# A change to a kernel

A Trainium2 kernel in Tile for eight cores. Each change is traced through the code before it is run; then its result is given, and at the end why.

## The inputs

From the reference program:

~~~python
kernel_name = 'mk_flamingo_gated_d2_seqx_r4_644b22'
~~~

The reference program's inputs, by name, type and shape, before any split over the cores:

~~~text
x: bfloat16 [8, 256, 256]
ctx_1024: bfloat16 [8, 77, 256]
g_xattn: bfloat16 [2]
g_ffn: bfloat16 [2]
L0_xattn_Wq: bfloat16 [256, 256]
L0_xattn_Wkv: bfloat16 [512, 256]
L0_xattn_Wout: bfloat16 [256, 256]
L0_xattn_bout: bfloat16 [256]
L0_ffn_w1: bfloat16 [8, 256, 704]
L0_ffn_w3: bfloat16 [8, 256, 704]
L0_ffn_w2: bfloat16 [8, 704, 256]
L1_xattn_W_q: bfloat16 [256, 256]
L1_xattn_b_q: bfloat16 [256]
L1_xattn_W_k: bfloat16 [256, 256]
L1_xattn_b_k: bfloat16 [256]
L1_xattn_W_v: bfloat16 [256, 256]
L1_xattn_b_v: bfloat16 [256]
L1_xattn_W_o: bfloat16 [256, 256]
L1_xattn_b_o: bfloat16 [256]
L1_ffn_ln_g: bfloat16 [256]
L1_ffn_ln_b: bfloat16 [256]
L1_ffn_Wr: bfloat16 [256, 7]
L1_ffn_W1: bfloat16 [7, 256, 1024]
L1_ffn_W3: bfloat16 [7, 256, 1024]
L1_ffn_W2: bfloat16 [7, 1024, 256]
L1_ffn_W1s: bfloat16 [256, 1024]
L1_ffn_W3s: bfloat16 [256, 1024]
L1_ffn_W2s: bfloat16 [1024, 256]
~~~

## The kernel

This version passes the check below.

~~~python
import numpy as np
import ml_dtypes
import concourse.bass as bass
import concourse.tile as tile
from concourse import mybir
BF = mybir.dt.bfloat16
F16 = mybir.dt.float16
F32 = mybir.dt.float32
ACT = mybir.ActivationFunctionType
ALU = mybir.AluOpType
AX = mybir.AxisListType
GROUPS = [list(range(8))]
EPS = 1e-5
CAP = 732
def input_shard_spec():
    c8 = ("core_a", "core_b", "hbm")
    return {
        "x": (None, c8, None),
        "L0_ffn_w1": (c8, None, None),
        "L0_ffn_w3": (c8, None, None),
        "L0_ffn_w2": (c8, None, None),
    }
def _consts():
    p = np.arange(128)
    ident = np.eye(128)
    blk = p // 32
    same = (blk[:, None] == blk[None, :]).astype(np.float64)
    tri = same * (p[:, None] < p[None, :])
    less = (blk[:, None] < blk[None, :]).astype(np.float64)
    cb = np.concatenate([ident, tri, same, 1.0 - same, less], axis=1).astype(ml_dtypes.bfloat16)
    ob = np.zeros((128, 8, 77))
    for g in range(8):
        ob[g, g, :] = -1.0
    iota = np.tile(np.arange(128), (128, 1))
    cb = np.concatenate([cb, ob.reshape(128, 616).astype(ml_dtypes.bfloat16), iota.astype(ml_dtypes.bfloat16)], axis=1)
    cf = np.zeros((128, 300), np.float32)
    for q in range(2):
        cf[:, q] = ((p // 16) % 2 == q)
        cf[:, 2 + q] = ((p // 32) % 2 == q)
    cf[:, 4] = -0.5
    cf[:, 5] = -0.5
    for g in range(4):
        cf[:, 6 + g] = (p // 32 == g)
    cf[:, 12:140] = np.eye(128)
    cf[p, 140 + (p // 64) * 32 + p % 32] = 1.0
    cf[:, 268:275] = 128.0 * np.arange(7)
    jr = np.arange(16)
    cf[:, 276:292] = 256 * (jr % 8)[None, :] + 2 * p[:, None] + (jr // 8)[None, :]
    return cb, cf
def kernel(tc, ins, outs):
    nc = tc.nc
    out = outs[0]
    V, S, T, G, SY = nc.vector, nc.scalar, nc.tensor, nc.gpsimd, nc.sync
    cb_np, cf_np = _consts()
    cb_d = nc.inline_tensor(cb_np, name="cb_tab")
    cf_d = nc.inline_tensor(cf_np, name="cf_tab")
    ids_d = nc.inline_tensor(np.arange(8, dtype=np.float32), name="ids_tab")
    with tc.sbuf_pool(name="sb", bufs=1) as sb, tc.psum_pool(name="ps", bufs=1) as pp:
        def st(shape, dt, name, bufs=1, tag=None):
            return sb.tile(shape, dt, name=name, tag=tag or name, bufs=bufs)
        def pa(name):
            return pp.tile([128, 2, 512], F32, name=name, tag="A", bufs=2)
        NB = {"m": 1, "av": 2, "pt": 1}
        def pb(name, dt=F32, tag="m"):
            return pp.tile([128, 512] if dt == F32 else [128, 1024], dt, name=name, tag=tag, bufs=NB[tag])
        cb = st([128, 1384], BF, "cb")
        cf = st([128, 300], F32, "cf")
        xb = st([128, 2, 256], BF, "xb")
        ctx = st([128, 5, 256], BF, "ctx")
        Wn = {}
        def ldw(name, rows, eng=SY):
            t = st([128, rows // 128, 256], BF, "ld_" + name)
            eng.dma_start(out=t[:], in_=ins[name].rearrange("(n p) d -> p n d", p=128))
            Wn[name] = t
        cfl = ins["ctx_1024"].rearrange("b k d -> (b k) d")
        warm = st([1, 2], F32, "warm")
        V.memset(warm[:], 0.0)
        SY.dma_start(out=xb[:, 0, :], in_=ins["x"][0:4].rearrange("b s d -> (b s) d"))
        S.dma_start(out=cb[:], in_=cb_d[:, :])
        SY.dma_start(out=ctx[:, 0:4, :], in_=cfl[0:512, :].rearrange("(n p) d -> p n d", p=128))
        ldw("L0_xattn_Wkv", 512, S)
        S.activation(warm[:, 1:2], warm[:, 0:1], ACT.Exp)
        SY.dma_start(out=ctx[0:104, 4, :], in_=cfl[512:616, :])
        SY.dma_start(out=cf[:], in_=cf_d[:, :])
        ldw("L0_xattn_Wq", 256)
        SY.dma_start(out=xb[:, 1, :], in_=ins["x"][4:8].rearrange("b s d -> (b s) d"))
        gt = st([128, 4], BF, "gt")
        SY.dma_start(out=gt[:, 0:2], in_=ins["g_xattn"][:].unsqueeze(0).to_broadcast([128, 2]))
        SY.dma_start(out=gt[:, 2:4], in_=ins["g_ffn"][:].unsqueeze(0).to_broadcast([128, 2]))
        brow = st([1, 2, 256], BF, "brow")
        SY.dma_start(out=brow[:, 0, :], in_=ins["L0_xattn_bout"][:].unsqueeze(0))
        SY.dma_start(out=brow[:, 1, :], in_=ins["L1_xattn_b_o"][:].unsqueeze(0))
        ldw("L0_xattn_Wout", 256)
        w1 = st([128, 2, 704], BF, "w1")
        w3 = st([128, 2, 704], BF, "w3")
        w2 = st([128, 6, 256], BF, "w2")
        SY.dma_start(out=w1[:], in_=ins["L0_ffn_w1"][0].rearrange("(k p) f -> p k f", p=128))
        SY.dma_start(out=w3[:], in_=ins["L0_ffn_w3"][0].rearrange("(k p) f -> p k f", p=128))
        SY.dma_start(out=w2[:, 0:5, :], in_=ins["L0_ffn_w2"][0, 0:640, :].rearrange("(n p) d -> p n d", p=128))
        SY.dma_start(out=w2[0:64, 5, :], in_=ins["L0_ffn_w2"][0, 640:704, :])
        for nm in ("L1_xattn_W_k", "L1_xattn_W_v", "L1_xattn_W_q", "L1_xattn_W_o"):
            ldw(nm, 256)
        bqk = st([1, 512], BF, "bqk")
        SY.dma_start(out=bqk[:, 0:256], in_=ins["L1_xattn_b_q"][:].unsqueeze(0))
        SY.dma_start(out=bqk[:, 256:512], in_=ins["L1_xattn_b_k"][:].unsqueeze(0))
        bcol = st([128, 4], BF, "bcol")
        with nc.allow_non_contiguous_dma(reason="bias columns"):
            for i, nm in enumerate(("L1_ffn_ln_g", "L1_ffn_ln_b")):
                SY.dma_start(out=bcol[:, 2 * i:2 * i + 2], in_=ins[nm].rearrange("(h p) -> p h", p=128))
            bvc = st([128, 2], BF, "bvc")
            SY.dma_start(out=bvc[:], in_=ins["L1_xattn_b_v"].rearrange("(h p) -> p h", p=128))
            wr = st([128, 2, 7], BF, "wr")
            SY.dma_start(out=wr[:], in_=ins["L1_ffn_Wr"].rearrange("(k p) e -> p k e", p=128))
        pid = nc.sync.partition_id()
        eix = st([128, 1], F32, "eix")
        SY.dma_start(out=eix[:], in_=ids_d[bass.ds(pid, 1)].unsqueeze(0).to_broadcast([128, 1]))
        W1 = st([128, 2, 1024], BF, "W1")
        W3 = st([128, 2, 1024], BF, "W3")
        W2 = st([128, 8, 256], BF, "W2")
        W1s = st([128, 2, 1024], BF, "W1s")
        W3s = st([128, 2, 1024], BF, "W3s")
        W2s = st([128, 8, 256], BF, "W2s")
        e7 = nc.s_assert_within(pid - pid // 7, 0, 6)
        SY.dma_start(out=W1s[:], in_=ins["L1_ffn_W1s"].rearrange("(k p) f -> p k f", p=128))
        SY.dma_start(out=W3s[:], in_=ins["L1_ffn_W3s"].rearrange("(k p) f -> p k f", p=128))
        SY.dma_start(out=W2s[:], in_=ins["L1_ffn_W2s"].rearrange("(n p) d -> p n d", p=128))
        SY.dma_start(out=W1[:], in_=ins["L1_ffn_W1"][bass.ds(e7, 1)].rearrange("o (k p) f -> p (o k) f", p=128))
        SY.dma_start(out=W3[:], in_=ins["L1_ffn_W3"][bass.ds(e7, 1)].rearrange("o (k p) f -> p (o k) f", p=128))
        SY.dma_start(out=W2[:], in_=ins["L1_ffn_W2"][bass.ds(e7, 1)].rearrange("o (n p) d -> p (o n) d", p=128))
        zall = nc.dram_tensor("zall", [8, 128, 512], BF, kind="Internal")
        yd = nc.dram_tensor("yd", [8, 128, 512], BF, kind="Internal")
        zer = st([128, 512], BF, "zer")
        V.memset(zer[:].bitcast(F32), 0.0)
        SY.dma_start(out=yd[:, :, :].rearrange("r p c -> p r c"), in_=zer[:].unsqueeze(1).to_broadcast([128, 8, 512]))
        ctxT = st([128, 2, 640], BF, "ctxT")
        G.memset(ctxT[:], 0.0)
        onesr = st([1, 512], BF, "onesr")
        G.memset(onesr[:], 1.0)
        def vtiles(l):
            r = [st([77, 8, 16, 17], BF, f"V{q}{l}") for q in "hl"]
            G.memset(r[0][:, :, :, 16:17], 1.0)
            G.memset(r[1][:, :, :, 16:17], 0.0)
            return r
        def ktiles(l):
            r = [[st([128, 2, 4, 4, 80], BF, f"K{q}{l}{n}") for q in "hl"] for n in range(2)]
            for n in range(2):
                for t in r[n]:
                    G.memset(t[:].rearrange("p h g b k -> p (h g b k)").bitcast(F32), 0.0)
            return r
        Kt0 = ktiles(0)
        Vt0 = vtiles(0)
        ident = cb[:, 0:128]
        identf = cf[:, 12:140]
        ident16 = st([128, 128], F16, "ident16")
        V.tensor_copy(ident16[:], ident)
        nones = cb[0:8, 640:1256]
        tg = st([128, 6], F32, "tg")
        S.activation(tg[:, 0:4], gt[:], ACT.Tanh)
        V.tensor_scalar(tg[:, 4:5], tg[:, 2:3], scalar1=0.5, scalar2=None, op0=ALU.mult)
        bcf = st([128, 4], F32, "bcf")
        def wT(name):
            t = Wn[name]
            rows = t.shape[1] * 128
            o = st([128, 2, rows], BF, "T_" + name)
            for h in range(rows // 256):
                ps = pb("wt", BF, "pt")
                psv = ps[:].rearrange("p (k o) -> p k o", k=2)
                for k in range(2):
                    for oo in range(2):
                        T.transpose(psv[:, k, oo * 128:(oo + 1) * 128], t[:, 2 * h + oo, k * 128:(k + 1) * 128], ident)
                (V.tensor_copy if h == 0 else S.copy)(o[:, :, h * 256:(h + 1) * 256], psv[:, :, 0:256])
            return o
        def ctx_tr():
            for k in range(2):
                ps = pb("ct", BF, "av")
                for n in range(5):
                    w = 128 if n < 4 else 104
                    T.transpose(ps[:, n * 128:n * 128 + w], ctx[0:w, n, k * 128:(k + 1) * 128], cb[0:w, 0:w])
                dst = ctxT[:, k, :].rearrange("p (b t) -> p b t", t=80)[:, :, 0:77]
                (S.copy if k else V.tensor_copy)(dst, ps[:, 0:616].rearrange("p (b t) -> p b t", t=77))
        def make_k(l, n, WkT, Kt):
            Kh, Kl = Kt[n]
            for half in range(2):
                ps = pb("kk", F32, "av")
                for k in range(2):
                    T.matmul(ps[:, 0:320], lhsT=WkT[:, k, half * 128:(half + 1) * 128],
                             rhs=ctxT[:, k, n * 320:(n + 1) * 320], start=(k == 0), stop=(k == 1 and l == 0))
                if l == 1:
                    T.matmul(ps[:, 0:320], lhsT=bqk[0:1, 256 + half * 128:256 + (half + 1) * 128], rhs=onesr[0:1, 0:320],
                             start=False, stop=True)
                kh = st([128, 320], BF, "kh", bufs=2)
                kl = st([128, 320], BF, "kl", bufs=2)
                S.copy(kh[:], ps[:, 0:320])
                V.tensor_sub(kl[:], ps[:, 0:320], kh[:])
                for g in range(4):
                    for src, dst, q in ((kh, Kh, 0), (kl, Kl, 1)):
                        r = slice(32 * g, 32 * g + 32)
                        dd = dst[r, half, g, :, :].rearrange("p b k -> p (b k)")
                        if q == 0 and g >= 2:
                            S.copy(dd, src[r, :])
                        elif q == 1 and g == 3:
                            G.tensor_copy(dd, src[r, :])
                        else:
                            V.tensor_copy(dd, src[r, :])
            return Kh, Kl
        def make_v(n, Vt, WvT, voff):
            for b in range(4 * n, 4 * n + 4):
                ps = pb("vv", F32, "av")
                for k in range(2):
                    T.matmul(ps[0:77, 0:256], lhsT=ctxT[:, k, b * 80:b * 80 + 77],
                             rhs=WvT[:, k, voff:voff + 256], start=(k == 0), stop=(k == 1))
                pv = ps[0:77, 0:256].rearrange("p (h d) -> p h d", h=16)
                S.copy(Vt[0][:, b, :, 0:16], pv)
                V.tensor_sub(Vt[1][:, b, :, 0:16], pv, Vt[0][:, b, :, 0:16])
        def stats(xin, nm):
            bs = st([128, 6], F32, "bs", bufs=2)
            mv = st([128, 2], F32, "mv", bufs=2)
            V.bn_stats(bs[:], xin)
            V.bn_aggr(mv[:], bs[:])
            return mv
        def rstd(vap, e0=EPS, mul=1.0):
            r = st([128, 1], F32, "rs", bufs=2)
            if mul == 1.0:
                V.tensor_scalar(r[:], vap, scalar1=e0, scalar2=None, op0=ALU.add)
            else:
                V.tensor_scalar(r[:], vap, scalar1=mul, scalar2=e0, op0=ALU.mult, op1=ALU.add)
            G.tensor_tensor(r[:], r[:], cf[:, 4:5], op=ALU.pow)
            return r
        def ln_t(xin, nm):
            mv = stats(xin, nm)
            r = rstd(mv[:, 1:2])
            xn = st([128, 256], F32, "xn", bufs=2)
            V.tensor_scalar(xn[:], xin, scalar1=mv[:, 0:1], scalar2=r[:], op0=ALU.subtract, op1=ALU.mult)
            xh = st([128, 2, 128], BF, "xh", bufs=2)
            xl = st([128, 2, 128], BF, "xl", bufs=2)
            ps = pb("xt")
            psv = ps[:, 0:256].rearrange("p (k t) -> p k t", k=2)
            for k in range(2):
                T.transpose(psv[:, k, :], xn[:, k * 128:(k + 1) * 128], identf)
            S.copy(xh[:], psv)
            V.tensor_sub(xl[:], psv, xh[:])
            return xh, xl
        def qproj(l, j, xhl, WqT):
            psq = pb("q", F32, "av")
            qh = st([128, 2, 4, 2, 32], BF, "qh", bufs=2)
            ql = st([128, 2, 4, 2, 32], BF, "ql", bufs=2)
            for half in range(2):
                o = psq[:, half * 128:(half + 1) * 128]
                for ti, xt in enumerate(xhl):
                    for k in range(2):
                        T.matmul(o, lhsT=WqT[:, k, half * 128:(half + 1) * 128], rhs=xt[:, k, :],
                                 start=(ti == 0 and k == 0), stop=(ti == 1 and k == 1 and l == 0))
                if l == 1:
                    T.matmul(o, lhsT=bqk[0:1, half * 128:(half + 1) * 128], rhs=onesr[0:1, 0:128], start=False, stop=True)
            for half in range(2):
                src = psq[:, half * 128:(half + 1) * 128].rearrange("p (b s) -> p b s", b=4)
                for par in range(2):
                    S.activation(qh[:, half, :, par, :], src, ACT.Copy, scale=cf[:, par:par + 1])
                    V.scalar_tensor_tensor(ql[:, half, :, par, :], src, cf[:, par:par + 1], qh[:, half, :, par, :],
                                           op0=ALU.mult, op1=ALU.subtract)
            return qh, ql
        def S1(c):
            i = c["i"]
            qh, ql = c["q"]
            Kh, Kl = c["K"]
            sc = c["sc"] = pa("sc")
            for half in range(2):
                for ti, (qq, kk) in enumerate(((qh, Kh), (ql, Kh), (qh, Kl))):
                    for bb in range(2):
                        b = (2 * i + bb) % 4
                        T.matmul(sc[64 * bb:64 * bb + 64, half, 0:308],
                                 lhsT=qq[:, half, b, :, :].rearrange("p a s -> p (a s)"),
                                 rhs=kk[:, half, :, b, 0:77], start=(ti == 0), stop=(ti == 2))
            scv = sc[:, :, 0:308].rearrange("p h (g k) -> p h g k", g=4)
            mx = c["mx"] = st([128, 8], BF, "mx", bufs=2)
            V.tensor_reduce(mx[:].rearrange("p (h g) -> p h g", h=2), scv, axis=AX.X, op=ALU.max)
        def S2(c):
            sc = c["sc"]
            mt = pb("mt", BF)[0:8, 0:128]
            T.transpose(mt, c["mx"][:], ident)
            mts = st([8, 128], BF, "mts", bufs=2)
            S.copy(mts[:], mt)
            for half in range(2):
                T.matmul(sc[:, half, 0:308], lhsT=mts[:], rhs=nones[:, half * 308:(half + 1) * 308], start=False, stop=True,
                         skip_group_check=True)
            pr = c["pr"] = st([128, 8, 77], F16, "pr", bufs=2)
            S.activation(pr[:].rearrange("p (h g) k -> p h (g k)", h=2), sc[:, :, 0:308], ACT.Exp, scale=0.25)
        def S3(c):
            pr = c["pr"]
            pt = pb("pt", F16, "pt")
            for pi in range(8):
                T.transpose(pt[0:77, pi * 128:(pi + 1) * 128], pr[:, pi, :], ident16[:])
            pts = c["pts"] = st([77, 8, 128], F16, "pts", bufs=2)
            ptv = pt[0:77, :].rearrange("p (g x) -> p g x", g=8)
            S.copy(pts[:, 0:4, :], ptv[:, 0:4, :])
            V.tensor_copy(pts[:, 4:8, :], ptv[:, 4:8, :])
        def S4(c):
            i, pts, Vx = c["i"], c["pts"], c["V"]
            av = c["av"] = pb("av", F32, "av")
            for pi in range(8):
                for ti in range(2):
                    for bb in range(2):
                        T.matmul(av[64 * bb:64 * bb + 64, pi * 34:(pi + 1) * 34], lhsT=pts[:, pi, 64 * bb:64 * bb + 64],
                                 rhs=Vx[ti][:, 2 * i + bb, 2 * pi:2 * pi + 2, :].rearrange("p a d -> p (a d)"), start=(ti == 0), stop=(ti == 1))
            avv = av[:, 0:272].rearrange("p (g a d) -> p g a d", g=8, a=2)
            ri = st([128, 8], F32, "ri", bufs=2)
            V.reciprocal(ri[:], avv[:, :, 0, 16])
            rm = st([128, 8, 2], F32, "rm", bufs=2)
            V.tensor_tensor(rm[:], ri[:].unsqueeze(2).to_broadcast([128, 8, 2]),
                            cf[:, 2:4].unsqueeze(1).to_broadcast([128, 8, 2]), op=ALU.mult)
            on = c["on"] = st([128, 8, 2, 16], F32, "on", bufs=2)
            V.tensor_tensor(on[:], avv[:, :, :, 0:16], rm[:].unsqueeze(3).to_broadcast([128, 8, 2, 16]), op=ALU.mult)
        def S5(c):
            i, av, (oh, ol) = c["i"], c["av"], c["o"]
            onf = c["on"][:].rearrange("p g a d -> p (g a d)")
            for half in range(2):
                T.matmul(av[:, 272 + half * 64:272 + (half + 1) * 64], lhsT=onf[:, half * 128:(half + 1) * 128], rhs=cf[:, 140:204],
                         start=True, stop=True)
            o0 = 64 * (i % 2)
            otv = av[:, 272:400].rearrange("p (h t) -> p h t", h=2)
            S.copy(oh[:, :, o0:o0 + 64], otv)
            V.tensor_sub(ol[:, :, o0:o0 + 64], otv, oh[:, :, o0:o0 + 64])
        def attn_pairs(q0, K, Vx, make_q1, proj_j):
            os_ = [otiles(), otiles()]
            C = [dict(i=i, K=K[i // 2], V=Vx, o=os_[i // 2]) for i in range(4)]
            C[0]["q"] = C[1]["q"] = q0
            S1(C[0]); S1(C[1])
            S2(C[0]); S2(C[1])
            C[2]["q"] = C[3]["q"] = make_q1()
            S3(C[0]); S1(C[2]); S4(C[0]); S3(C[1]); S2(C[2]); S5(C[0]); S1(C[3])
            S4(C[1]); S3(C[2]); S2(C[3]); S5(C[1]); proj_j(0, *os_[0]); S4(C[2]); S3(C[3]); S5(C[2]); S4(C[3]); S5(C[3])
            proj_j(1, *os_[1])
        def proj(j, oh, ol, WoT, bias_row, tgcol, xin, xout):
            po = pb("po")
            first = True
            for osrc in (oh, ol):
                for half in range(2):
                    T.matmul(po[:, 0:256], lhsT=osrc[:, half, :], rhs=WoT[:, half, :], start=first, stop=False)
                    first = False
            T.matmul(po[:, 0:256], lhsT=onesr[0:1, 0:128], rhs=bias_row, start=False, stop=True)
            V.scalar_tensor_tensor(xout, po[:, 0:256], tgcol, xin, op0=ALU.mult, op1=ALU.add)
        def otiles():
            return (st([128, 2, 128], BF, "oh", bufs=2), st([128, 2, 128], BF, "ol", bufs=2))
        def xtile(nm):
            return [st([128, 256], F32, f"{nm}{j}") for j in range(2)]
        x1 = xtile("x1")
        ctx_tr()
        xa = ln_t(xb[:, 0, :], "a0")
        WkvT = wT("L0_xattn_Wkv")
        WqT0 = wT("L0_xattn_Wq")
        q0 = qproj(0, 0, xa, WqT0)
        K0 = [make_k(0, 0, WkvT, Kt0)]
        make_v(0, Vt0, WkvT, 256)
        q1 = qproj(0, 1, ln_t(xb[:, 1, :], "a0"), WqT0)
        K0.append(make_k(0, 1, WkvT, Kt0))
        make_v(1, Vt0, WkvT, 256)
        WoT0 = wT("L0_xattn_Wout")
        attn_pairs(q0, K0, Vt0, lambda: q1,
                   lambda j, oh, ol: proj(j, oh, ol, WoT0, brow[0:1, 0, :], tg[:, 0:1], xb[:, j, :], x1[j][:]))
        x2 = xtile("x2")
        def ffn0(j):
            xhl = ln_t(x1[j][:], "f0")
            h0 = [st([128, 6, 128], BF, f"h0{q}", bufs=2) for q in "hl"]
            for fs, nf in ((0, 4), (4, 2)):
                gu = pa("gu")
                for fi in range(nf):
                    f = fs + fi
                    m = 128 if f < 5 else 64
                    for wi, w in ((0, w1), (1, w3)):
                        for ti in range(2):
                            for k in range(2):
                                T.matmul(gu[0:m, wi, fi * 128:(fi + 1) * 128], lhsT=w[:, k, f * 128:f * 128 + m], rhs=xhl[ti][:, k, :],
                                         start=(k == 0 and ti == 0), stop=(k == 1 and ti == 1))
                sg = st([128, 512], F32, "sgf", bufs=2)
                hf = st([128, 512], F32, "hf", bufs=2)
                for (m, a, b) in (((128, 0, 512),) if nf == 4 else ((128, 0, 128), (64, 128, 256))):
                    f0, f1 = fs + a // 128, fs + b // 128
                    S.activation(sg[0:m, a:b], gu[0:m, 0, a:b], ACT.Tanh, scale=0.5)
                    V.scalar_tensor_tensor(hf[0:m, a:b], sg[0:m, a:b], 1.0, gu[0:m, 0, a:b], op0=ALU.add, op1=ALU.mult)
                    V.tensor_mul(hf[0:m, a:b], hf[0:m, a:b], gu[0:m, 1, a:b])
                    hh = h0[0][0:m, f0:f1, :].rearrange("p f t -> p (f t)")
                    S.copy(hh, hf[0:m, a:b])
                    V.tensor_sub(h0[1][0:m, f0:f1, :].rearrange("p f t -> p (f t)"), hf[0:m, a:b], hh)
            po = pb("po")
            for f in range(6):
                m = 128 if f < 5 else 64
                for ti in range(2):
                    T.matmul(po[:, 0:256], lhsT=h0[ti][0:m, f, :], rhs=w2[0:m, f, :],
                             start=(f == 0 and ti == 0), stop=(f == 5 and ti == 1))
            V.scalar_tensor_tensor(x2[j][:], po[:, 0:256], tg[:, 4:5], x1[j][:], op0=ALU.mult, op1=ALU.add)
        Kt1 = ktiles(1)
        Vt1 = vtiles(1)
        ffn0(0)
        WkT1, WvT1, WqT1, WoT1 = [wT("L1_xattn_" + n) for n in ("W_k", "W_v", "W_q", "W_o")]
        K1 = [make_k(1, 0, WkT1, Kt1)]
        make_v(0, Vt1, WvT1, 0)
        ffn0(1)
        K1.append(make_k(1, 1, WkT1, Kt1))
        make_v(1, Vt1, WvT1, 0)
        ps = pb("bo", F32, "av")
        for k in range(2):
            T.matmul(ps[0:1, 0:256], lhsT=bvc[:, k:k + 1], rhs=WoT1[:, k, :], start=(k == 0), stop=(k == 1))
        brow1 = st([1, 256], BF, "brow1")
        V.tensor_add(brow1[:], ps[0:1, 0:256], brow[:, 1, :])
        G.tensor_copy(bcf[:], bcol[:])
        wr32 = st([128, 2, 7], F32, "wr32")
        G.tensor_copy(wr32[:], wr[:])
        ps = pb("cr", F32, "av")
        for k in range(2):
            T.matmul(ps[0:1, 0:7], lhsT=bcf[:, 2 + k:3 + k], rhs=wr32[:, k, :], start=(k == 0), stop=(k == 1))
        crow = st([1, 7], F32, "crow")
        S.copy(crow[:], ps[0:1, 0:7])
        wg32 = st([128, 2, 7], F32, "wg32")
        for k in range(2):
            G.tensor_scalar(wg32[:, k, :], wr32[:, k, :], scalar1=bcf[:, k:k + 1], scalar2=None, op0=ALU.mult)
        ones32 = st([1, 128], F32, "ones32")
        G.memset(ones32[:], 1.0)
        x3 = xtile("x3")
        q0 = qproj(1, 0, ln_t(x2[0][:], "a1"), WqT1)
        attn_pairs(q0, K1, Vt1, lambda: qproj(1, 1, ln_t(x2[1][:], "a1"), WqT1),
                   lambda j, oh, ol: proj(j, oh, ol, WoT1, brow1[:], tg[:, 1:2], x2[j][:], x3[j][:]))
        hT = st([128, 2, 256], BF, "hT")
        zT32 = st([128, 2, 256], F32, "zT32")
        zb = st([128, 2, 256], BF, "zb")
        info = st([128, 2, 4], F32, "info")
        G.memset(info[:], 0.0)
        iall = st([128, 8, 8], F32, "iall")
        lg = st([128, 2, 8], F32, "lg")
        G.memset(lg[:], -1e30)
        on32 = st([128, 32], F32, "on32")
        G.memset(on32[:], 1.0)
        for j in range(2):
            mv = stats(x3[j][:], "m")
            r = rstd(mv[:, 1:2], e0=EPS * EPS, mul=1.0 + EPS)
            z = st([128, 256], F32, "xn", bufs=2)
            V.tensor_scalar(z[:], x3[j][:], scalar1=mv[:, 0:1], scalar2=r[:], op0=ALU.subtract, op1=ALU.mult)
            S.copy(zb[:, j, :], z[:])
            ps = pb("xt")
            for k in range(2):
                T.transpose(ps[:, k * 128:(k + 1) * 128], z[:, k * 128:(k + 1) * 128], identf)
            zTj = zT32[:, :, j * 128:(j + 1) * 128]
            V.tensor_copy(zTj, ps[:, 0:256].rearrange("p (k t) -> p k t", k=2))
            T.matmul(ps[:, 256:263], lhsT=ones32[:], rhs=crow[:], start=True, stop=False)
            for k in range(2):
                T.matmul(ps[:, 256:263], lhsT=zT32[:, k, j * 128:(j + 1) * 128], rhs=wg32[:, k, :], start=False, stop=(k == 1))
            V.tensor_copy(lg[:, j, 0:7], ps[:, 256:263])
            m8 = st([128, 8], F32, "m8", bufs=2)
            i8 = st([128, 8], mybir.dt.uint32, "i8", bufs=2)
            V.max(m8[:], lg[:, j, :])
            V.max_index(i8[:], m8[:], lg[:, j, :])
            V.tensor_sub(info[:, j, 2:3], m8[:, 1:2], m8[:, 0:1])
            V.tensor_copy(info[:, j, 0:2], i8[:, 0:2])
            for k in range(2):
                S.activation(hT[:, k, j * 128:(j + 1) * 128], zT32[:, k, j * 128:(j + 1) * 128], ACT.Identity,
                             scale=bcf[:, k:k + 1], bias=bcf[:, 2 + k:3 + k])
        zdr = zall[:, :, :]
        with tc.collective(replica_groups=GROUPS, shared_outs=[zdr, iall[:]], sems=2) as cc:
            i1 = cc.remote_dma_broadcast_einops(zdr, zb[:].rearrange("p j d -> p (j d)"), remote_sem=cc.sems[0], repeat="R p c -> S R p c")
            i2 = cc.remote_dma_broadcast_einops(iall[:], info[:].rearrange("p j c -> p (j c)"), remote_sem=cc.sems[1], repeat="R p c -> S p R c")
            cc.wait_inc(cc.sems[1], i2, acquire=[iall[:]])
            cc.wait_inc(cc.sems[0], i1, acquire=[zdr])
        iv = iall[:].rearrange("p r (j c) -> p c j r", c=4)
        M = st([128, 2, 2, 8], F32, "M")
        Mb = st([128, 32], BF, "Mb")
        for c in range(2):
            V.tensor_scalar(M[:, c], iv[:, c], scalar1=eix[:], scalar2=None, op0=ALU.is_equal)
        Mf = M[:].rearrange("p c j r -> p (c j r)")
        V.tensor_copy(Mb[:], Mf)
        In = st([128, 32], F32, "In")
        V.tensor_tensor_scan(In[:], on32[:], Mf, 0.0, op0=ALU.mult, op1=ALU.add)
        E = st([128, 32], BF, "E")
        V.tensor_sub(E[:], In[:], Mf)
        Ms = st([128, 4], BF, "Ms")
        V.tensor_sub(Ms[:], In[:].rearrange("p (a r) -> p a r", r=8)[:, :, 7], E[:].rearrange("p (a r) -> p a r", r=8)[:, :, 0])
        eg = st([128, 2, 8], F32, "eg")
        S.activation(eg[:], iv[:, 2], ACT.Exp)
        gt2 = st([128, 2, 2, 8], F32, "gt2")
        ps = pb("pos")
        T.matmul(ps[:, 0:32], lhsT=cb[:, 128:256], rhs=Mb[:], start=True, stop=False)
        T.matmul(ps[:, 0:32], lhsT=cb[:, 256:384], rhs=E[:], start=False, stop=False)
        T.matmul(ps[:, 0:32], lhsT=cb[:, 384:512], rhs=E[:].rearrange("p (a r) -> p a r", r=8)[:, :, 0:1].to_broadcast([128, 4, 8]), start=False, stop=False)
        T.matmul(ps[:, 0:32], lhsT=cb[:, 512:640], rhs=Ms[:].unsqueeze(2).to_broadcast([128, 4, 8]), start=False, stop=True)
        V.tensor_scalar_add(gt2[:, 1], eg[:], 1.0)
        V.reciprocal(gt2[:, 0], gt2[:, 1])
        V.tensor_mul(gt2[:, 1], gt2[:, 0], eg[:])
        km = st([128, 32], F32, "km")
        V.scalar_tensor_tensor(km[:], ps[:, 0:32], float(CAP), Mf, op0=ALU.is_lt, op1=ALU.mult)
        qq = st([128, 32], F32, "qq")
        V.scalar_tensor_tensor(qq[:], ps[:, 0:32], 4096.0, km[:], op0=ALU.subtract, op1=ALU.mult)
        pt16 = st([128, 16], F32, "pt16")
        V.scalar_tensor_tensor(pt16[:], qq[:, 0:16], 4096.0, qq[:, 16:32], op0=ALU.add, op1=ALU.add)
        wv = st([128, 2, 2, 8], F32, "wv")
        V.tensor_mul(wv[:], km[:].rearrange("p (c j r) -> p c j r", c=2, j=2), gt2[:])
        wt = st([128, 16], F32, "wt")
        V.tensor_add(wt[:].rearrange("p (j r) -> p j r", j=2), wv[:, 0], wv[:, 1])
        GE = st([128, 16, 7], F32, "GE")
        V.tensor_tensor(GE[:], pt16[:].unsqueeze(2).to_broadcast([128, 16, 7]), cf[:, 268:275].unsqueeze(1).to_broadcast([128, 16, 7]),
                        op=ALU.is_ge)
        ah = st([128, 16], F32, "ah")
        V.tensor_reduce(ah[:], GE[:, :, 1:6], axis=AX.X, op=ALU.add)
        bl = st([128, 16], F16, "bl")
        V.scalar_tensor_tensor(bl[:], ah[:], -128.0, pt16[:], op0=ALU.mult, op1=ALU.add)
        iota = cb[:, 1256:1384]
        OB = st([128, 16, 128], F16, "OB", tag="Kl01")
        A1 = st([128, 16, 6], F32, "A1")
        RA = st([128, 16, 3, 6], F16, "RA")
        psl = pb("lst")
        def onehots(h):
            V.tensor_tensor(OB[:, 8 * h:8 * h + 8, :], iota.unsqueeze(1).to_broadcast([128, 8, 128]),
                            bl[:, 8 * h:8 * h + 8].unsqueeze(2).to_broadcast([128, 8, 128]), op=ALU.is_equal)
        def lists(h):
            for t in range(8 * h, 8 * h + 8):
                last = T.matmul(psl[:, 0:18], lhsT=OB[:, t, :], rhs=RA[:, t].rearrange("p c a -> p (c a)"), start=(t == 0), stop=(t == 15))
            return last
        V.tensor_sub(A1[:], GE[:, :, 0:6], GE[:, :, 1:7])
        V.tensor_tensor(RA[:, :, 0, :], A1[:], cf[:, 276:292].unsqueeze(2).to_broadcast([128, 16, 6]), op=ALU.mult)
        V.tensor_copy(RA[:, :, 2, :], A1[:])
        V.tensor_tensor(RA[:, :, 1, :], A1[:], wt[:].unsqueeze(2).to_broadcast([128, 16, 6]), op=ALU.mult)
        onehots(0)
        lists(0)
        onehots(1)
        pe_last = lists(1)
        gidx = st([128, 6], mybir.dt.uint32, "gidx")
        V.tensor_copy(gidx[:], psl[:, 0:6])
        lst = st([128, 18], F32, "lst")
        V.tensor_copy(lst[:], psl[:, 0:18])
        sidf = st([128, 6], F32, "sidf")
        V.scalar_tensor_tensor(sidf[:], lst[:, 12:18], -8192.0, lst[:, 0:6], op0=ALU.mult, op1=ALU.add)
        sidx = st([128, 6], mybir.dt.uint32, "sidx")
        dve_last = V.tensor_scalar(sidx[:], sidf[:], scalar1=8192.0, scalar2=None, op0=ALU.add)
        zrows = zdr.rearrange("r p (j d) -> (r p j) d", j=2)
        yrows = yd[:, :, :].rearrange("r p (j d) -> (r p j) d", j=2)
        xe = st([128, 6, 256], BF, "xe")
        for a in range(6):
            G.indirect_dma_start(out=xe[:, a, :], out_offset=None, in_=zrows, in_offset=bass.IndirectOffsetOnAxis(ap=gidx[:, a:a + 1], axis=0))
        def mlp1(rhs_of, A, B, hout):
            for f2 in range(4):
                gu = pa("gu")
                for fi in range(2):
                    f = 2 * f2 + fi
                    for wi, w in ((0, A), (1, B)):
                        for k in range(2):
                            T.matmul(gu[:, wi, fi * 256:(fi + 1) * 256], lhsT=w[:, k, f * 128:(f + 1) * 128], rhs=rhs_of(k),
                                     start=(k == 0), stop=(k == 1))
                sg = st([128, 512], BF, "sg", bufs=2)
                S.activation(sg[:], gu[:, 0, :], ACT.Silu)
                V.tensor_mul(hout[:, 2 * f2:2 * f2 + 2, :].rearrange("p f t -> p (f t)"), sg[:], gu[:, 1, :])
        ys = st([128, 6, 256], BF, "ys")
        scat = []
        for q in range(3):
            pt = pb("xeT", BF, "pt")
            ptv = pt[:, 0:512].rearrange("p (k t) -> p k t", k=2)
            for a in range(2):
                for k in range(2):
                    T.transpose(ptv[:, k, a * 128:(a + 1) * 128], xe[:, 2 * q + a, k * 128:(k + 1) * 128], ident)
            xT = st([128, 2, 256], BF, "xT", bufs=2)
            S.activation(xT[:, 0, :], ptv[:, 0, :], ACT.Identity, scale=bcf[:, 0:1], bias=bcf[:, 2:3])
            V.tensor_scalar(xT[:, 1, :], ptv[:, 1, :], scalar1=bcf[:, 1:2], scalar2=bcf[:, 3:4], op0=ALU.mult, op1=ALU.add)
            he = st([128, 8, 256], BF, "he", tag=("Kh00", "Kl00", "Kh01")[q])
            mlp1(lambda k: xT[:, k, :], W1, W3, he)
            for a in range(2):
                po = pb("po", F32, "av")
                for f in range(8):
                    T.matmul(po[:, 0:256], lhsT=he[:, f, a * 128:(a + 1) * 128], rhs=W2[:, f, :], start=(f == 0), stop=(f == 7))
                ai = 2 * q + a
                S.activation(ys[:, ai, :], po[:, 0:256], ACT.Copy, scale=lst[:, 6 + ai:7 + ai])
                sc_i = G.indirect_dma_start(out=yrows, out_offset=bass.IndirectOffsetOnAxis(ap=sidx[:, ai:ai + 1], axis=0),
                                            in_=ys[:, ai, :], in_offset=None, oob_is_err=False)
                for prev in scat:
                    tc.declare_no_dep(sc_i.ins, prev.ins, reason="the slots of one expert hold different tokens")
                scat.append(sc_i)
        hs = st([128, 8, 256], BF, "hs", tag="Kh10")
        with tc.issue_after(pe_last.ins), tc.issue_after(dve_last.ins):
            mlp1(lambda k: hT[:, k, :], W1s, W3s, hs)
        xs = xtile("xs")
        for j in range(2):
            po = pb("po", F32, "av")
            for f in range(8):
                T.matmul(po[:, 0:256], lhsT=hs[:, f, j * 128:(j + 1) * 128], rhs=W2s[:, f, :], start=(f == 0), stop=(f == 7))
            V.scalar_tensor_tensor(xs[j][:], po[:, 0:256], tg[:, 3:4], x3[j][:], op0=ALU.mult, op1=ALU.add)
        yall = st([128, 8, 512], BF, "yall")
        with tc.collective(replica_groups=GROUPS, shared_outs=[yall[:]], sems=1) as cc:
            i1 = cc.remote_dma_broadcast_einops(yall[:], yd[:, :, :], remote_sem=cc.sems[0], rearrange="R S p c -> S p R c")
            cc.wait_inc(cc.sems[0], i1, acquire=[yall[:]])
        obs = [st([128, 256], BF, f"ob{j}") for j in range(2)]
        oall = [st([128, 8, 256], BF, f"oall{j}") for j in range(2)]
        for j in range(2):
            po = pb("po", F32, "av")
            for e in range(8):
                T.matmul(po[:, 0:256], lhsT=ident, rhs=yall[:, e, j * 256:(j + 1) * 256], start=(e == 0), stop=(e == 7))
            V.scalar_tensor_tensor(obs[j][:], po[:, 0:256], tg[:, 3:4], xs[j][:], op0=ALU.mult, op1=ALU.add)
        with tc.collective(replica_groups=GROUPS, shared_outs=[oall[0][:], oall[1][:]], sems=2) as cc:
            inc = [cc.remote_dma_broadcast_einops(oall[j][:], obs[j][:], remote_sem=cc.sems[j], repeat="R p c -> S p R c") for j in range(2)]
            for j in range(2):
                cc.wait_inc(cc.sems[j], inc[j], acquire=[oall[j][:]])
        for b in range(8):
            j, b4 = b // 4, b % 4
            (SY if b % 2 else S).dma_start(out=out[b].rearrange("(r s) d -> s r d", r=8), in_=oall[j][b4 * 32:b4 * 32 + 32, :, :])
~~~

## The check

Each version is built for the chip and then run in the instruction-level simulator with its race detector on. The run must end, and the outputs must be finite and agree with the reference within bounds. A version can fail by a data race, a semaphore race, a deadlock, NaN or inf, wrong values, a read of memory that it has not written, or a refusal by the build. The simulator fills memory that was never written with NaN and refuses most reads of bytes that still belong to an earlier tile. Tile gives a tile its slot at its first write; tiles of one tag take their slots in the order in which the code first writes them, while other ready work may be reordered; a deadlock over slots is found when the kernel is built.

## Change 1, to the kernel above

~~~diff
--- before.py
+++ after.py
@@ -60,8 +60,8 @@
             return sb.tile(shape, dt, name=name, tag=tag or name, bufs=bufs)
         def pa(name):
             return pp.tile([128, 2, 512], F32, name=name, tag="A", bufs=2)
-        NB = {"m": 1, "av": 2, "pt": 1}
-        def pb(name, dt=F32, tag="m"):
+        NB = {"b": 2, "av": 2}
+        def pb(name, dt=F32, tag="b"):
             return pp.tile([128, 512] if dt == F32 else [128, 1024], dt, name=name, tag=tag, bufs=NB[tag])
         cb = st([128, 1384], BF, "cb")
         cf = st([128, 300], F32, "cf")
@@ -133,9 +133,9 @@
         V.memset(zer[:].bitcast(F32), 0.0)
         SY.dma_start(out=yd[:, :, :].rearrange("r p c -> p r c"), in_=zer[:].unsqueeze(1).to_broadcast([128, 8, 512]))
         ctxT = st([128, 2, 640], BF, "ctxT")
-        G.memset(ctxT[:], 0.0)
+        V.memset(ctxT[:].rearrange("p k t -> p (k t)").bitcast(F32), 0.0)
         onesr = st([1, 512], BF, "onesr")
-        G.memset(onesr[:], 1.0)
+        V.memset(onesr[:], 1.0)
         def vtiles(l):
             r = [st([77, 8, 16, 17], BF, f"V{q}{l}") for q in "hl"]
             G.memset(r[0][:, :, :, 16:17], 1.0)
@@ -163,7 +163,7 @@
             rows = t.shape[1] * 128
             o = st([128, 2, rows], BF, "T_" + name)
             for h in range(rows // 256):
-                ps = pb("wt", BF, "pt")
+                ps = pb("wt", BF)
                 psv = ps[:].rearrange("p (k o) -> p k o", k=2)
                 for k in range(2):
                     for oo in range(2):
@@ -226,11 +226,13 @@
                 V.tensor_scalar(r[:], vap, scalar1=mul, scalar2=e0, op0=ALU.mult, op1=ALU.add)
             G.tensor_tensor(r[:], r[:], cf[:, 4:5], op=ALU.pow)
             return r
-        def ln_t(xin, nm):
+        def ln_n(xin, nm):
             mv = stats(xin, nm)
             r = rstd(mv[:, 1:2])
             xn = st([128, 256], F32, "xn", bufs=2)
             V.tensor_scalar(xn[:], xin, scalar1=mv[:, 0:1], scalar2=r[:], op0=ALU.subtract, op1=ALU.mult)
+            return xn
+        def tr_n(xn):
             xh = st([128, 2, 128], BF, "xh", bufs=2)
             xl = st([128, 2, 128], BF, "xl", bufs=2)
             ps = pb("xt")
@@ -240,23 +242,25 @@
             S.copy(xh[:], psv)
             V.tensor_sub(xl[:], psv, xh[:])
             return xh, xl
+        def ln_t(xin, nm):
+            return tr_n(ln_n(xin, nm))
         def qproj(l, j, xhl, WqT):
-            psq = pb("q", F32, "av")
             qh = st([128, 2, 4, 2, 32], BF, "qh", bufs=2)
             ql = st([128, 2, 4, 2, 32], BF, "ql", bufs=2)
             for half in range(2):
-                o = psq[:, half * 128:(half + 1) * 128]
+                psq = pb("q", F32, "av")
+                o = psq[:, 0:128]
                 for ti, xt in enumerate(xhl):
                     for k in range(2):
                         T.matmul(o, lhsT=WqT[:, k, half * 128:(half + 1) * 128], rhs=xt[:, k, :],
                                  start=(ti == 0 and k == 0), stop=(ti == 1 and k == 1 and l == 0))
                 if l == 1:
                     T.matmul(o, lhsT=bqk[0:1, half * 128:(half + 1) * 128], rhs=onesr[0:1, 0:128], start=False, stop=True)
-            for half in range(2):
-                src = psq[:, half * 128:(half + 1) * 128].rearrange("p (b s) -> p b s", b=4)
+                ov = o.rearrange("p (b s) -> p b s", b=4)
                 for par in range(2):
-                    S.activation(qh[:, half, :, par, :], src, ACT.Copy, scale=cf[:, par:par + 1])
-                    V.scalar_tensor_tensor(ql[:, half, :, par, :], src, cf[:, par:par + 1], qh[:, half, :, par, :],
+                    S.activation(qh[:, half, :, par, :], ov, ACT.Copy, scale=cf[:, par:par + 1])
+                for par in range(2):
+                    V.scalar_tensor_tensor(ql[:, half, :, par, :], ov, cf[:, par:par + 1], qh[:, half, :, par, :],
                                            op0=ALU.mult, op1=ALU.subtract)
             return qh, ql
         def S1(c):
@@ -287,13 +291,12 @@
             S.activation(pr[:].rearrange("p (h g) k -> p h (g k)", h=2), sc[:, :, 0:308], ACT.Exp, scale=0.25)
         def S3(c):
             pr = c["pr"]
-            pt = pb("pt", F16, "pt")
+            pt = pb("pt", F16)
             for pi in range(8):
                 T.transpose(pt[0:77, pi * 128:(pi + 1) * 128], pr[:, pi, :], ident16[:])
             pts = c["pts"] = st([77, 8, 128], F16, "pts", bufs=2)
             ptv = pt[0:77, :].rearrange("p (g x) -> p g x", g=8)
-            S.copy(pts[:, 0:4, :], ptv[:, 0:4, :])
-            V.tensor_copy(pts[:, 4:8, :], ptv[:, 4:8, :])
+            (S.copy if c["i"] % 2 else V.tensor_copy)(pts[:], ptv)
         def S4(c):
             i, pts, Vx = c["i"], c["pts"], c["V"]
             av = c["av"] = pb("av", F32, "av")
@@ -316,18 +319,21 @@
             for half in range(2):
                 T.matmul(av[:, 272 + half * 64:272 + (half + 1) * 64], lhsT=onf[:, half * 128:(half + 1) * 128], rhs=cf[:, 140:204],
                          start=True, stop=True)
+            otv = av[:, 272:400].rearrange("p (h t) -> p h t", h=2)
             o0 = 64 * (i % 2)
-            otv = av[:, 272:400].rearrange("p (h t) -> p h t", h=2)
             S.copy(oh[:, :, o0:o0 + 64], otv)
             V.tensor_sub(ol[:, :, o0:o0 + 64], otv, oh[:, :, o0:o0 + 64])
-        def attn_pairs(q0, K, Vx, make_q1, proj_j):
+        def attn_pairs(q, K, Vx, hook1, hook2, proj_j):
             os_ = [otiles(), otiles()]
-            C = [dict(i=i, K=K[i // 2], V=Vx, o=os_[i // 2]) for i in range(4)]
-            C[0]["q"] = C[1]["q"] = q0
-            S1(C[0]); S1(C[1])
-            S2(C[0]); S2(C[1])
-            C[2]["q"] = C[3]["q"] = make_q1()
-            S3(C[0]); S1(C[2]); S4(C[0]); S3(C[1]); S2(C[2]); S5(C[0]); S1(C[3])
+            C = [dict(i=i, V=Vx, o=os_[i // 2]) for i in range(4)]
+            def s1(i):
+                C[i]["q"], C[i]["K"] = q[i // 2], K[i // 2]
+                S1(C[i])
+            s1(0); s1(1)
+            hook1()
+            S2(C[0]); S2(C[1]); S3(C[0])
+            hook2()
+            s1(2); S4(C[0]); S3(C[1]); S2(C[2]); S5(C[0]); s1(3)
             S4(C[1]); S3(C[2]); S2(C[3]); S5(C[1]); proj_j(0, *os_[0]); S4(C[2]); S3(C[3]); S5(C[2]); S4(C[3]); S5(C[3])
             proj_j(1, *os_[1])
         def proj(j, oh, ol, WoT, bias_row, tgcol, xin, xout):
@@ -344,19 +350,22 @@
         def xtile(nm):
             return [st([128, 256], F32, f"{nm}{j}") for j in range(2)]
         x1 = xtile("x1")
+        xn0 = ln_n(xb[:, 0, :], "a0")
         ctx_tr()
-        xa = ln_t(xb[:, 0, :], "a0")
         WkvT = wT("L0_xattn_Wkv")
         WqT0 = wT("L0_xattn_Wq")
-        q0 = qproj(0, 0, xa, WqT0)
         K0 = [make_k(0, 0, WkvT, Kt0)]
+        q0 = [qproj(0, 0, tr_n(xn0), WqT0)]
         make_v(0, Vt0, WkvT, 256)
-        q1 = qproj(0, 1, ln_t(xb[:, 1, :], "a0"), WqT0)
-        K0.append(make_k(0, 1, WkvT, Kt0))
-        make_v(1, Vt0, WkvT, 256)
-        WoT0 = wT("L0_xattn_Wout")
-        attn_pairs(q0, K0, Vt0, lambda: q1,
-                   lambda j, oh, ol: proj(j, oh, ol, WoT0, brow[0:1, 0, :], tg[:, 0:1], xb[:, j, :], x1[j][:]))
+        WT0 = {}
+        def hook1():
+            K0.append(make_k(0, 1, WkvT, Kt0))
+            q0.append(qproj(0, 1, ln_t(xb[:, 1, :], "a0"), WqT0))
+        def hook2():
+            make_v(1, Vt0, WkvT, 256)
+            WT0["o"] = wT("L0_xattn_Wout")
+        attn_pairs(q0, K0, Vt0, hook1, hook2,
+                   lambda j, oh, ol: proj(j, oh, ol, WT0["o"], brow[0:1, 0, :], tg[:, 0:1], xb[:, j, :], x1[j][:]))
         x2 = xtile("x2")
         def ffn0(j):
             xhl = ln_t(x1[j][:], "f0")
@@ -416,11 +425,11 @@
         ones32 = st([1, 128], F32, "ones32")
         G.memset(ones32[:], 1.0)
         x3 = xtile("x3")
-        q0 = qproj(1, 0, ln_t(x2[0][:], "a1"), WqT1)
-        attn_pairs(q0, K1, Vt1, lambda: qproj(1, 1, ln_t(x2[1][:], "a1"), WqT1),
+        q1 = [qproj(1, 0, ln_t(x2[0][:], "a1"), WqT1)]
+        attn_pairs(q1, K1, Vt1, lambda: q1.append(qproj(1, 1, ln_t(x2[1][:], "a1"), WqT1)), lambda: None,
                    lambda j, oh, ol: proj(j, oh, ol, WoT1, brow1[:], tg[:, 1:2], x2[j][:], x3[j][:]))
         hT = st([128, 2, 256], BF, "hT")
-        zT32 = st([128, 2, 256], F32, "zT32")
+        zT32 = st([128, 2, 2, 128], F32, "zT32")
         zb = st([128, 2, 256], BF, "zb")
         info = st([128, 2, 4], F32, "info")
         G.memset(info[:], 0.0)
@@ -438,11 +447,11 @@
             ps = pb("xt")
             for k in range(2):
                 T.transpose(ps[:, k * 128:(k + 1) * 128], z[:, k * 128:(k + 1) * 128], identf)
-            zTj = zT32[:, :, j * 128:(j + 1) * 128]
+            zTj = zT32[:, j]
             V.tensor_copy(zTj, ps[:, 0:256].rearrange("p (k t) -> p k t", k=2))
             T.matmul(ps[:, 256:263], lhsT=ones32[:], rhs=crow[:], start=True, stop=False)
             for k in range(2):
-                T.matmul(ps[:, 256:263], lhsT=zT32[:, k, j * 128:(j + 1) * 128], rhs=wg32[:, k, :], start=False, stop=(k == 1))
+                T.matmul(ps[:, 256:263], lhsT=zT32[:, j, k, :], rhs=wg32[:, k, :], start=False, stop=(k == 1))
             V.tensor_copy(lg[:, j, 0:7], ps[:, 256:263])
             m8 = st([128, 8], F32, "m8", bufs=2)
             i8 = st([128, 8], mybir.dt.uint32, "i8", bufs=2)
@@ -451,7 +460,7 @@
             V.tensor_sub(info[:, j, 2:3], m8[:, 1:2], m8[:, 0:1])
             V.tensor_copy(info[:, j, 0:2], i8[:, 0:2])
             for k in range(2):
-                S.activation(hT[:, k, j * 128:(j + 1) * 128], zT32[:, k, j * 128:(j + 1) * 128], ACT.Identity,
+                S.activation(hT[:, k, j * 128:(j + 1) * 128], zT32[:, j, k, :], ACT.Identity,
                              scale=bcf[:, k:k + 1], bias=bcf[:, 2 + k:3 + k])
         zdr = zall[:, :, :]
         with tc.collective(replica_groups=GROUPS, shared_outs=[zdr, iall[:]], sems=2) as cc:
@@ -548,7 +557,7 @@
         ys = st([128, 6, 256], BF, "ys")
         scat = []
         for q in range(3):
-            pt = pb("xeT", BF, "pt")
+            pt = pb("xeT", BF)
             ptv = pt[:, 0:512].rearrange("p (k t) -> p k t", k=2)
             for a in range(2):
                 for k in range(2):
~~~

### Trace

1. The diff, in order:
- `NB = {"b": 2, "av": 2}`, default tag `"b"`: the PSUM tags `m` and `pt` (one slot each) become one tag of two slots.
- `ctxT` and `onesr` memsets move from `G` to `V`; `ctxT` is viewed as F32.
- `wT`, `S3`, `xeT` drop the tag argument, so they use `b`.
- `ln_t` is split into `ln_n` (SBUF tile `xn`) and `tr_n` (PSUM `xt`, SBUF `xh`/`xl`).
- `qproj` takes one `av` tile per half, with the subtracts after both activations.
- `S3` makes one copy of `[77,8,128]` on ScalarE or VectorE by parity.
- `S5` only moves the `otv` line.
- `attn_pairs` takes lists `q`, `K` and two hooks; `s1(i)` looks them up late.
- The layer 0 driver moves K, Q, V of batch half 1 and `WoT0` into the hooks. Layer 1 uses a list `q1`.
- `zT32` becomes `[128,2,2,128]`, indexed j, k, t.

2. PSUM space. `A` has 2 tiles of 2 x 512 x 4 = 4096 bytes, which is 4 banks. `b` has 2 and `av` has 2. The sum is 8 banks, exactly the 8 of a partition. A `b` tile is 512 x 4 or 1024 x 2 = 2048 bytes, so each dtype fits one bank.

3. Does any `pb` call still ask for `m` or `pt`, which would be a missing key? Callers: `wt`, `pt`, `xeT` were edited; `mt`, `xt`, `po` in `proj` and `ffn0`, `pos`, `lst` use the default; `ct`, `kk`, `vv`, `q`, `av`, `bo`, `cr` and the last `po` tiles pass `"av"`. No stale key remains.

4. Slots of `b`: can a tile wait for a later tile of the tag? First writes in layer 0 begin: `wt` twice for Wkv, `wt` for Wq, `xt`, then inside `attn_pairs` `xt` (hook1), `mt0`, `mt1`, `pt0`, `wt` (hook2), `pt1`, `mt2`. Each is fully read in the function that writes it: `wT` ends with its copy, `tr_n` with `V.tensor_sub(xl[:], psv, xh[:])`, `S2` with `S.copy(mts[:], mt)`, `S3` with the one copy. In code order one is live at a time. At the end, `psl = pb("lst")` is called while the `pos` tile `ps` has already had its last read in `qq`; `psl` is first written in `lists(0)`. `psl` is last read by `lst`, before `xeT` is written. No cycle arises with two slots.

5. Slots of `av`. `qproj` takes tile 1 for half 0 and finishes its four reads, then tile 2 for half 1. In the pair loop an `av` lives from `S4` to `S5`: `S4(C[0])` to `S5(C[0])`, then `S4(C[1])` to `S5(C[1])`, later 2 and 3. Hook1's `kk` and `q` and hook2's `vv` come before `S4(C[0])`. At most one is long-lived, so two slots suffice.

6. Slots of `A`. `s1(0)` and `s1(1)` fill both and hold them across hook1. Hook1 calls only `make_k`, `ln_t` and `qproj`, none of which calls `pa`. `S2(C[0])` ends with the Exp that frees `sc0` before `s1(2)`; `sc1` is freed in `S2(C[1])` before `s1(3)`. Closed.

7. SBUF rotations with 2 slots. `mx`: the third, in `s1(2)`, follows `S2(C[0])`, which reads `mx0`. `pr`: the third, in `S2(C[2])`, follows `S3(C[0])`. `pts`: 0 is read in `S4(C[0])`, 1 in `S4(C[1])`, and 2 is written in `S3(C[2])` after both. `qh`/`ql`: layer 0 writes two and layer 1's first follows all of layer 0's S1 calls. `xn`: `xn0` waits from `ln_n` until `tr_n(xn0)`, and the next `xn` comes in hook1. `oh`/`ol` are allocated in pairs as before. None is overtaken.

8. Names and late lookups. `s1(0)`, `s1(1)` read `q[0]`, `K[0]`, present at entry. Hook1 appends `K0[1]` and `q0[1]` to the same list objects passed in. `s1(2)` and `s1(3)` read index 1 afterwards. `proj_j(0)` reads `WT0["o"]`, set in hook2. In layer 1 `K1` already has two entries and the lambda appends to `q1`, assigned the line before. `C` keeps `V` and `o`; `S1` sets `sc` and `mx`. Could `S4(C[2])` read V rows 4 and 5 before they exist? `make_v(1, ...)` in hook2 writes b = 4..7 earlier in the code, so the read depends on it.

9. `qproj` accumulation. Half 0: four matmuls, start only on `ti == 0 and k == 0`, into columns 0:128 of its own bank. The Trainium skill's PSUM page says a `first_mm` clears bits over the whole bank and the quadrants written, so a separate bank per half is at least as safe. In layer 1 the bias matmul has `start=False, stop=True` and closes the group. `ov` is `[128,4,32]`, matching `qh[:, half, :, par, :]`. The reordered subtracts read `qh` of the same `par`, written by the activation just before. The VectorE instruction has one PSUM tensor, one SBUF tensor and a pointer scalar, which respects the one-PSUM-input limit. ScalarE and VectorE reads of that bank belong to one tile, whose same-bank accesses are serialized.

10. `S3`. Eight transposes fill columns 0..1023 of partitions 0:77; the copy reads exactly that `[77,8,128]`. Each output run is 128 two-byte elements from an aligned offset, so the pairwise write of a 2-byte transpose, described on the same page, lands in place. C indices 0 and 2 use VectorE, 1 and 3 ScalarE, both able to read PSUM.

11. Memsets. `ctxT` has 2 x 640 = 1280 BF elements per partition, contiguous, 640 F32 words; zero has the same bits. `onesr` is BF on one partition. `ctx_tr` later writes 8 x 77 of each 80 columns, and the padding keeps the zeros. `make_k`'s 320-column read is therefore all written, and its order after the memset follows the tile.

12. `zT32`. The copy writes `zT32[:, j]` as `[128,2,128]` from a `p k t` view, so shapes agree. The readers are the router matmul `zT32[:, j, k, :]` and the `hT` activation with the same index; both were updated. No other line names it. The size stays 2048 bytes per partition, and the other SBUF tiles do not grow.

13. Layer 0 operands at the moved places: `xn0` reads `xb[:, 0, :]` and `cf`, both loaded; `tr_n` runs after `make_k` but reads only `xn0`. Hook1 between `S1` and `S2` touches neither `sc` bank, so the `start=False` shift in `S2` still adds onto scores whose bits are set. Nothing in the collectives or semaphores changes.

14. Weighing. The riskiest access is `S4`/`S1` on second-half data produced inside the hooks; `s1` looks it up after the appends and the dependencies follow the tiles. The next risk, a slot cycle on merged tag `b`, closes because each tile is consumed before the next first write in code order. No fault was found, and the forecast is a pass.

Verdict before the run: it passes the check (chance of passing: 91 in 100).

### Result

The version passed the check.

## Why change 1 passed

A near version was refused by the build:

~~~text
AssertionError: matmul: the stationary operand (lhsT) lowers to [[512, 128], [128, 2], [1, 32]], which must be a [K, M] pattern with exactly one free dimension (got 3 dims including the partition dim); slice or rearrange lhsT so its free dims merge (the compiler back end: "RHS AP can only have one free dimension")
~~~

From that version to this one:

~~~diff
--- before.py
+++ after.py
@@ -246,6 +246,6 @@
             return tr_n(ln_n(xin, nm))
         def qproj(l, j, xhl, WqT):
-            qh = st([128, 2, 2, 4, 32], BF, "qh", bufs=2)
-            ql = st([128, 2, 2, 4, 32], BF, "ql", bufs=2)
+            qh = st([128, 2, 4, 2, 32], BF, "qh", bufs=2)
+            ql = st([128, 2, 4, 2, 32], BF, "ql", bufs=2)
             for half in range(2):
                 psq = pb("q", F32, "av")
@@ -257,9 +257,10 @@
                 if l == 1:
                     T.matmul(o, lhsT=bqk[0:1, half * 128:(half + 1) * 128], rhs=onesr[0:1, 0:128], start=False, stop=True)
+                ov = o.rearrange("p (b s) -> p b s", b=4)
                 for par in range(2):
-                    S.activation(qh[:, half, par].rearrange("p b s -> p (b s)"), o, ACT.Copy, scale=cf[:, par:par + 1])
+                    S.activation(qh[:, half, :, par, :], ov, ACT.Copy, scale=cf[:, par:par + 1])
                 for par in range(2):
-                    V.scalar_tensor_tensor(ql[:, half, par].rearrange("p b s -> p (b s)"), o, cf[:, par:par + 1],
-                                           qh[:, half, par].rearrange("p b s -> p (b s)"), op0=ALU.mult, op1=ALU.subtract)
+                    V.scalar_tensor_tensor(ql[:, half, :, par, :], ov, cf[:, par:par + 1], qh[:, half, :, par, :],
+                                           op0=ALU.mult, op1=ALU.subtract)
             return qh, ql
         def S1(c):
@@ -273,5 +274,5 @@
                         b = (2 * i + bb) % 4
                         T.matmul(sc[64 * bb:64 * bb + 64, half, 0:308],
-                                 lhsT=qq[:, half, :, b, :],
+                                 lhsT=qq[:, half, b, :, :].rearrange("p a s -> p (a s)"),
                                  rhs=kk[:, half, :, b, 0:77], start=(ti == 0), stop=(ti == 2))
             scv = sc[:, :, 0:308].rearrange("p h (g k) -> p h g k", g=4)
@@ -320,6 +321,7 @@
                          start=True, stop=True)
             otv = av[:, 272:400].rearrange("p (h t) -> p h t", h=2)
-            S.copy(oh[:, i % 2], otv)
-            V.tensor_sub(ol[:, i % 2], otv, oh[:, i % 2])
+            o0 = 64 * (i % 2)
+            S.copy(oh[:, :, o0:o0 + 64], otv)
+            V.tensor_sub(ol[:, :, o0:o0 + 64], otv, oh[:, :, o0:o0 + 64])
         def attn_pairs(q, K, Vx, hook1, hook2, proj_j):
             os_ = [otiles(), otiles()]
@@ -340,10 +342,10 @@
             for osrc in (oh, ol):
                 for half in range(2):
-                    T.matmul(po[:, 0:256], lhsT=osrc[:, :, half, :], rhs=WoT[:, half, :], start=first, stop=False)
+                    T.matmul(po[:, 0:256], lhsT=osrc[:, half, :], rhs=WoT[:, half, :], start=first, stop=False)
                     first = False
             T.matmul(po[:, 0:256], lhsT=onesr[0:1, 0:128], rhs=bias_row, start=False, stop=True)
             V.scalar_tensor_tensor(xout, po[:, 0:256], tgcol, xin, op0=ALU.mult, op1=ALU.add)
         def otiles():
-            return (st([128, 2, 2, 64], BF, "oh", bufs=2), st([128, 2, 2, 64], BF, "ol", bufs=2))
+            return (st([128, 2, 128], BF, "oh", bufs=2), st([128, 2, 128], BF, "ol", bufs=2))
         def xtile(nm):
             return [st([128, 256], F32, f"{nm}{j}") for j in range(2)]
~~~

`S1` is where the near version broke. This change rewrites the `qproj` lines that fill `qh` and `ql`, and `S1` feeds those tiles to TensorE as the stationary operand. The allocation stays `[128, 2, 4, 2, 32]`. With `half` and `b` fixed, `qq[:, half, b, :, :].rearrange("p a s -> p (a s)")` is 2 x 32 = 64 consecutive elements, one free dimension. The writers `qh[:, half, :, par, :]`, whose output pattern this change keeps, take the strided side, with `ov` split into `b` and `s` to match.

The near version allocated `[128, 2, 2, 4, 32]` and passed `qq[:, half, :, b, :]`. A row is 512 elements, consecutive `par` blocks are 4 x 32 = 128 apart, and 32 elements are contiguous. That is exactly the message's `[[512, 128], [128, 2], [1, 32]]`, so the two free dimensions cannot merge. The deciding rule comes from the message: `lhsT` must be a [K, M] pattern with one free dimension.

Its `osrc[:, :, half, :]` on a `[128, 2, 2, 64]` tile has the same form (128 apart, 64 long) and would likely be refused too, not run. Here `osrc[:, half, :]` is 128 contiguous elements. The merged PSUM tags hold as well: 4 + 2 + 2 banks, with each `b` tile read out, in the order of the code, before the next one is written.

On a chip. No chip run of this version is shown, and a pass in the simulator leaves that open.

The trace in hindsight. The forecast was right. Steps 2 and 4 to 8 carried it: the bank sum, the slot order and the late lookups recount correctly. Step 13 is false in "reads only xn0": `tr_n` also passes `identf`, a slice of `cf`, to `T.transpose`; `cf` is loaded by DMA and already read by `rstd`, so nothing follows from it. Step 9's "just before" does not hold for `par` 0: both activations now come first, so its subtract directly follows the activation of `par` 1; its own activation still precedes it, so nothing follows from that either. Step 9 checked the shapes and engine inputs of the new `qh` writes, yet no step examined the free dimensions of `S1`'s `lhsT`, where the near version failed. The result settles, for the build and the simulator, the slot order of tag `b` and the hooks' late lookups.

To carry over. When a change reorders the dimensions of a tile that is later sliced as `lhsT`, write out the steps of that slice and check that its free dimensions merge into one; put the stride on the elementwise writer instead.
